# A change to a kernel

A Trainium2 kernel in raw Bass. Each change is traced through the code before it is run; then its result is given, and at the end why.

## The inputs

From the reference program:

~~~python
kernel_name = 'mk_vit_tower_postln_d1_tok_img1024_r4_b4d672'
~~~

The reference program's inputs, by name, type and shape:

~~~text
x: float32 [128, 3, 84, 84]
L0_tok_pixel_masks: float32 [4, 1, 168, 168]
L0_tok_conv_w: float32 [256, 3, 14, 14]
L0_tok_class_emb: float32 [256]
L0_tok_la_ln_q_g: float32 [256]
L0_tok_la_ln_q_b: float32 [256]
L0_tok_la_wq: float32 [256, 256]
L0_tok_la_ln_kv_g: float32 [256]
L0_tok_la_ln_kv_b: float32 [256]
L0_tok_la_wkv: float32 [256, 512]
L0_tok_la_proj_w: float32 [256, 256]
L0_tok_la_proj_b: float32 [256]
L0_tok_ga_ln_q_g: float32 [256]
L0_tok_ga_ln_q_b: float32 [256]
L0_tok_ga_wq: float32 [256, 256]
L0_tok_ga_ln_kv_g: float32 [256]
L0_tok_ga_ln_kv_b: float32 [256]
L0_tok_ga_wkv: float32 [256, 512]
L0_tok_ga_proj_w: float32 [256, 256]
L0_tok_ga_proj_b: float32 [256]
L0_tok_mod_w: float32 [256, 256]
L0_tok_mod_b: float32 [256]
L0_attn_Wq: float32 [256, 256]
L0_attn_bq: float32 [256]
L0_attn_Wk: float32 [256, 256]
L0_attn_bk: float32 [256]
L0_attn_Wv: float32 [256, 256]
L0_attn_bv: float32 [256]
L0_attn_rel_emb: float32 [16, 1023]
L0_ffn_W1: float32 [8, 256, 1024]
L0_ffn_b1: float32 [8, 1024]
L0_ffn_W2: float32 [8, 1024, 256]
L0_ffn_b2: float32 [8, 256]
L0_ffn_Wg: float32 [256, 8]
L0_ffn_bg: float32 [8]
~~~

## The kernel

This version passes the check below. Parts that the changes do not touch are left out, as marked.

~~~python
from contextlib import ExitStack
import concourse.bass as bass
from concourse import mybir
ALU = mybir.AluOpType
ACT = mybir.ActivationFunctionType
F32 = mybir.dt.float32
F32R = mybir.dt.float32r
U32 = mybir.dt.uint32
AX_X = mybir.AxisListType.X
EPS = 1e-5
def build(nc, x, conv_w, class_emb, q_g, q_b, wq, kv_g, kv_b, wkv, proj_w, proj_b, gq_g, gq_b, gwq,
          gkv_g, gkv_b, gwkv, gproj_w, gproj_b, mod_w, mod_b, aWq, abq, aWk, abk, aWv, abv, rel,
          W1, b1, W2, b2, Wg, bg, out):
    B, CIN, IMG, _ = x.shape
    C = conv_w.shape[0]
    PS = conv_w.shape[2]
    P = 128
    KC = C // P
    GRID = IMG // PS
    CS = 3
    NW = (GRID // CS) ** 2
    NP = CS * CS
    NT = NW * NP
    H8 = 8
    DH = C // H8
    T = NW + 1
    H16 = rel.shape[0]
    DK = C // H16
    E, _, HID = W1.shape
    J = HID // P
    assert B == P and C == 256 and GRID == 2 * CS and NW == 4 and E == 8
    LINES = CIN * PS
    CL = P // PS
    K = CL * PS
    NK = -(-LINES // CL)
    START = [min(k * CL, LINES - CL) for k in range(NK)]
    OVER = ((NK - 1) * CL - START[-1]) * PS
    CW = C + 2
    GROUPS = [(0, 3), (3, NK)]
    TOK = T * P
    HALF = TOK // 2
    BANKS = -(-T // 2)
    with ExitStack() as ctx:
        def sb(name, shape, dt=F32):
            return ctx.enter_context(nc.sbuf_tensor(name, shape, dt))
        def sem(name):
            return ctx.enter_context(nc.semaphore(name))
        psum = ctx.enter_context(nc.psum_tensor("psum", [P, 8, 512], F32))
        PATCH_BANK = (0, 1, 2)
        CONV_BANK = (3, 4)
        TURN_BANK = 5
        RESULT_BANK = (6, 7)
        HIDDEN_BANK = (0, 2)
        EXPERT_BANK = 4
        GATE_BANK = 7
# ... lines 56 to 59 left out
        wg_sb = sb("wg_sb", [P, KC, E])
        b2_sb = sb("b2_sb", [E, C])
        qkv_w = sb("qkv_w", [P, KC, 3 * C])
        rows_in = sb("rows_in", [E * J + 2 * KC, P])
# ... lines 64 to 67 left out
        row = {name: sb("row_" + name, [P, width]) for name, width in (
            ("q_g", C), ("q_b", C), ("proj_b", C), ("gkv_g", C), ("gkv_b", C), ("gproj_b", C), ("mod_b", C),
            ("class", C), ("qkv_b", 3 * C), ("bg", E))}
        rel_rows = sb("rel_rows", [P, H16, 2 * T - 1])
        conv_mean = sb("conv_mean", [P, 2, NK])
# ... lines 73 to 89 left out
        def sbt(name, shape, dt=F32):
            return tokenizer_memory.enter_context(nc.sbuf_tensor(name, shape, dt))
        lines = sbt("lines", [P, CS, LINES, IMG])
        patches = sbt("patches", [P, 3, LINES * PS])
        conv_hi = sbt("conv_hi", [P, NK, CW], F32R)
        conv_lo = sbt("conv_lo", [P, NK, CW], F32R)
# ... lines 96 to 103 left out
        wq_sb = sbt("wq_sb", [P, KC, C])
        proj_sb = sbt("proj_sb", [P, KC, C])
        gwkv_sb = sbt("gwkv_sb", [P, KC, 2 * C])
        gproj_sb = sbt("gproj_sb", [P, KC, C])
        mod_sb = sbt("mod_sb", [P, KC, C])
        kv_bias = sbt("kv_bias", [P, 2 * C])
# ... lines 110 to 119 left out
        agg = sbt("agg", [P, C])
        kvln = sbt("kvln", [P, C])
        gagg = sbt("gagg", [P, C])
        junk = sbt("junk", [P, C])
        work = sbt("work", [P, C])
        start_memory = ExitStack()
        def sbs(name, shape, dt=F32):
            return start_memory.enter_context(nc.sbuf_tensor(name, shape, dt))
        conv_raw = sbs("conv_raw", [P, KC, LINES * PS])
        conv_f = sbs("conv_f", [P, NK, CW])
        wkv_raw = sbs("wkv_raw", [P, KC, 2 * C])
        kvb_wide = sbs("kvb_wide", [P, KC, P])
        gwq_sb = sbs("gwq_sb", [P, KC, C])
        row["gq_g"] = sbs("row_gq_g", [P, C])
        row["gq_b"] = sbs("row_gq_b", [P, C])
        class_ln = sbs("class_ln", [P, C])
        start_memory.close()
        prod = sbt("prod", [P, NP, C])
        gkv_sb = sbt("gkv_sb", [P, NW, 2 * C])
# ... lines 139 to 158 left out
        gates = sb("gates", [P, T, E])
        gates_t = sb("gates_t", [E, T, P])
        acc = sb("acc", [P, T, C])
        h_f = sb("h_f", [P, 2, TOK])
        h_hi = sb("h_hi", [P, 2, TOK], F32R)
        h_lo = sb("h_lo", [P, 2, TOK], F32R)
        fin = sb("fin", [P, T, C])
        first_loaded = sem("first_loaded")
        early_loaded = sem("early_loaded")
        late_loaded = sem("late_loaded")
        lines_loaded = [sem(f"lines_loaded_{r}") for r in range(CS)]
        w1_loaded = sem("w1_loaded")
        w2_loaded = sem("w2_loaded")
        stored = sem("stored")
        ident_made = sem("ident_made")
        consts_made = sem("consts_made")
        conv_w_turned = sem("conv_w_turned")
        conv_w_centred = sem("conv_w_centred")
        conv_w_split = sem("conv_w_split")
        cols_turned = sem("cols_turned")
        cols_copied = sem("cols_copied")
        kvb_widened = sem("kvb_widened")
        kv_bias_made = sem("kv_bias_made")
        kv_bias_copied = sem("kv_bias_copied")
        wkv_split = sem("wkv_split")
        patches_gathered = sem("patches_gathered")
        patch_turned = sem("patch_turned")
        patch_hi_done = sem("patch_hi_done")
        patch_lo_done = sem("patch_lo_done")
# ... lines 188 to 235 left out
        RED, QUERY, SCORE, WEIGH, SUM, PROJ, LOCAL, MOD, GKV, TOKEN, GSCORE, QKV, QKVB = (
            10, 11, 13, 16, 18, 21, 23, 24, 25, 26, 27, 27, 29)
        CLASSQ = 6
        GATT = NP * (NW - 1) + GSCORE + 1
        CLASSO = GATT + 2
        SPLIT0 = NT + 2
        STEPS = CLASSO + 6
        def extras(s):
            found = [(kind, w) for w in range(NW) for kind, at in
                     (("query", QUERY), ("proj", PROJ), ("mod", MOD), ("gkv", GKV), ("qkv", QKV))
                     if s == NP * w + at]
            if s == CLASSQ:
                found.append(("gquery", 0))
            if s == CLASSO:
                found.append(("gproj", 0))
            if s == CLASSO + 3:
                found.append(("qkv", NW))
            return found
# ... lines 254 to 266 left out
        def copied(kind, w, part=0):
            return result_order.index((kind, w, part)) + 1
        def slot_of(t):
            w, n = divmod(t, NP)
            return n // CS, ((w % 2) * CS + n % CS) * PS
        VAR_ORDER = [found for s in range(STEPS) for found in
# ... lines 273 to 276 left out
        POW_ORDER = VAR_ORDER
        LATE = 26
        POOL_ROWS = 2
        DVE_ORDER = [2, 0, 3, 4, 1]
        def attention_product(eng, half, i, b):
            if half == 0:
                return eng.tensor_tensor(att_prod[:, b], akv[:, :, 0:C],
                                         aq[:, i, :].unsqueeze(1).broadcast_to([P, T, C]), ALU.mult)
            return eng.tensor_tensor(att_prod[:, b].rearrange("p j (h d) -> p j h d", h=H16),
                                     akv[:, :, C:2 * C].rearrange("p j (h d) -> p j h d", h=H16),
                                     att_s[:, 1, i].rearrange("p h j -> p j h").unsqueeze(3).broadcast_to(
                                         [P, T, H16, DK]), ALU.mult)
        block = ctx.enter_context(nc.Block())
        @block.sync
        def _(sp):
            rows_of = x.rearrange("b c (r k) x -> r b c (k x)", k=PS)
            def load_lines(hy, r):
                sp.dma_start(lines[:, r].rearrange("p (c k) x -> p c (k x)", c=CIN),
                             rows_of[hy * CS + r]).then_inc(lines_loaded[r], 16)
            load_lines(0, 0)
            load_lines(0, 1)
            load_lines(0, 2)
            for r in range(CS):
                sp.wait_ge(patches_gathered, NP + CS * r + CS)
                load_lines(1, r)
            sp.wait_ge(patches_gathered, NT)
            sp.dma_start(w1_raw[:], W1[0].rearrange("(k p) h -> p k h", p=P)).then_inc(w1_loaded, 16)
            sp.dma_start(w2_raw[:], W2[0].rearrange("(j p) c -> p j c", p=P)).then_inc(w2_loaded, 16)
            w1_rows = W1.rearrange("e (k p) h -> e p k h", p=P)
            w2_rows = W2.rearrange("e (j p) c -> e p j c", p=P)
            with sp.Fori(1, E) as e:
                sp.wait_ge(w_lo_done, J * e - J // 2)
                sp.dma_start(w1_raw[:], w1_rows[bass.ds(e, 1)].rearrange("e p k h -> (e p) k h")
                             ).then_inc(w1_loaded, 16)
                sp.wait_ge(w_lo_done, J * e)
                sp.dma_start(w2_raw[:], w2_rows[bass.ds(e, 1)].rearrange("e p j c -> (e p) j c")
                             ).then_inc(w2_loaded, 16)
            for i in range(T):
                sp.wait_ge(fin_done, i + 1)
                sp.dma_start(out[:, i, :], fin[:, i, :]).then_inc(stored, 16)
            sp.wait_ge(stored, 16 * T)
        def piece(j):
            if j < J // 2:
                k, h = divmod(j, J // 2 // KC)
                wide = HID * KC // (J // 2)
                cut = slice(h * wide, (h + 1) * wide)
                return w1_raw[:, k, cut], lambda u: w1_hi[u][:, k, cut], lambda u: w1_lo[u][:, k, cut]
            a = (j - J // 2) * 2
            return w2_raw[:, a:a + 2, :], lambda u: w2_hi[u][:, a:a + 2, :], lambda u: w2_lo[u][:, a:a + 2, :]
        @block.scalar
        def _(act):
            def load(dst, src, which):
                act.dma_start(dst, src).then_inc(which, 16)
            def broadcast(name, src):
                load(row[name][:], src.partition_broadcast(P), late_loaded)
            load(conv_raw[:], conv_w.rearrange("(h o) c y x -> o h (c y x)", o=P), first_loaded)
            load(rows_in[0:E * J], b1.rearrange("e (j p) -> (e j) p", p=P), early_loaded)
            load(rows_in[E * J:E * J + KC], kv_g.rearrange("(k p) -> k p", p=P), early_loaded)
            load(rows_in[E * J + KC:E * J + 2 * KC], kv_b.rearrange("(k p) -> k p", p=P), early_loaded)
            load(wkv_raw[:], wkv.rearrange("(k p) n -> p k n", p=P), early_loaded)
            for name, src in (("class", class_emb), ("gq_g", gq_g), ("gq_b", gq_b), ("q_g", q_g), ("q_b", q_b),
                              ("proj_b", proj_b), ("gkv_g", gkv_g), ("gkv_b", gkv_b), ("gproj_b", gproj_b),
                              ("mod_b", mod_b), ("bg", bg)):
                broadcast(name, src)
            for n, src in enumerate((abq, abk, abv)):
                load(row["qkv_b"][:, n * C:(n + 1) * C], src.partition_broadcast(P), late_loaded)
            load(rel_rows[:], rel[:, 0:2 * T - 1].partition_broadcast(P), late_loaded)
            for dst, src in ((wq_sb[:], wq), (gwq_sb[:], gwq), (proj_sb[:], proj_w), (gwkv_sb[:], gwkv),
                             (mod_sb[:], mod_w), (gproj_sb[:], gproj_w), (qkv_w[:, :, 0:C], aWq),
                             (qkv_w[:, :, C:2 * C], aWk), (qkv_w[:, :, 2 * C:3 * C], aWv), (wg_sb[:], Wg)):
                load(dst, src.rearrange("(k p) n -> p k n", p=P), late_loaded)
            load(b2_sb[:], b2, late_loaded)
            act.wait_ge(cols_turned, 1)
            nc.scalar.activation(cols[:], psum[:, RESULT_BANK[0], 0:E * J + 2 * KC], ACT.Copy).then_inc(cols_copied, 1)
            act.wait_ge(kv_bias_made, 1)
            nc.scalar.activation(kv_bias[:], psum[:, RESULT_BANK[1], :], ACT.Copy).then_inc(kv_bias_copied, 1)
            def patch_highs(t):
                if t >= 2:
                    act.wait_ge(conv_done, t - 1)
                for g, (a, b) in enumerate(GROUPS):
                    act.wait_ge(patch_turned, 2 * t + g + 1)
                    nc.scalar.activation(patch_hi[0:K, t % 2, a:b, :],
                                         psum[0:K, PATCH_BANK[(2 * t + g) % 3], 0:(b - a) * P],
                                         ACT.Copy).then_inc(patch_hi_done, 1)
            def copy_centred(t):
                act.wait_ge(conv_done, t + 1)
                if t >= 3:
                    act.wait_ge(turned, turn_order.index(("kv", t - 3)) + 1)
                    act.wait_ge(sumsq_done, t - 2)
                    act.wait_ge(red_summed, t - 2)
                nc.scalar.activation(cen[:, t % 3, :], psum[:, CONV_BANK[t % 2], 0:CW], ACT.Copy).then_inc(cen_copied, 1)
            def copy_turned(item):
                i = turn_order.index(item)
                act.wait_ge(turned, i + 1)
                if item[0] == "kv":
                    dst = turn_hi[:, item[1] % 2, :]
                else:
                    dst = turn_f[:, plain_turns[i] % 3, :]
                nc.scalar.activation(dst, psum[:, TURN_BANK, 0:C], ACT.Copy).then_inc(turn_copied, 1)
            def copy_result(kind, w, part):
                i = result_order.index((kind, w, part))
                act.wait_ge(projected, i + 1)
                src = psum[:, RESULT_BANK[i % 2], :]
                if kind == "kv":
                    v, n = divmod(w, NP)
                    if v >= 2 and n == 0:
                        act.wait_ge(agg_done, v - 1)
                        act.wait_ge(pool_weighed, v - 1)
                    nc.scalar.activation(kv[:, v % 2, n, :], src, ACT.Copy).then_inc(result_copied, 1)
                elif kind == "query":
                    nc.scalar.activation(q_sb[:, w % 2, :], src[:, 0:C], ACT.Copy, scale=C ** -0.5
                                         ).then_inc(result_copied, 1)
                elif kind == "gquery":
                    nc.scalar.activation(gq_sb[:], src[:, 0:C], ACT.Copy, scale=C ** -0.5).then_inc(result_copied, 1)
                elif kind == "gkv":
                    nc.scalar.activation(gkv_sb[:, w, :], src, ACT.Copy).then_inc(result_copied, 1)
                elif kind == "qkv":
                    dst = qkv_res[:, 0:2 * C] if part == 0 else qkv_res[:, 2 * C:3 * C]
                    if w >= 1:
                        act.wait_ge(qkv_done, w)
                    nc.scalar.activation(dst, src[:, 0:dst.shape[1]], ACT.Copy).then_inc(result_copied, 1)
                else:
                    nc.scalar.activation(res[:, ("proj", "mod", "gproj").index(kind), :], src[:, 0:C],
                                         ACT.Copy).then_inc(result_copied, 1)
            for s in range(STEPS):
                if s < NT:
                    patch_highs(s)
                if 0 <= s - 2 < NT:
                    copy_turned(("kv", s - 2))
                if 0 <= s - 1 < NT:
                    copy_centred(s - 1)
                if 0 <= s - 2 < NT:
                    copy_result("kv", s - 2, 0)
                for kind, w in extras(s - 1):
                    copy_result(kind, w, 0)
                    if kind == "qkv":
                        copy_result(kind, w, 1)
                for item in extras(s):
                    copy_turned(item)
                for w in range(NW):
                    if s == NP * w + SCORE + 2:
                        act.wait_ge(shifted, w + 1)
                        nc.scalar.activation(score[:, 2], score[:, 1], ACT.Exp).then_inc(exp_done, 1)
                if SPLIT0 <= s < SPLIT0 + J:
                    j = s - SPLIT0
                    act.wait_ge(w1_loaded if j < J // 2 else w2_loaded, 16)
                    raw, hi, _ = piece(j)
                    nc.scalar.activation(hi(0), raw, ACT.Copy).then_inc(w_hi_done, 1)
                if s == GATT:
                    act.wait_ge(shifted, NW + 1)
                    nc.scalar.activation(gscore[:, 2], gscore[:, 1], ACT.Exp).then_inc(exp_done, 1)
            act.wait_ge(shifted, NW + 2)
            nc.scalar.activation(att_s[:, 2], att_s[:, 1], ACT.Exp).then_inc(exp_done, 1)
            for i in range(T):
                act.wait_ge(xt_turned, i + 1)
                nc.scalar.activation(xt_f[:, :, i * P:(i + 1) * P],
                                     psum[:, RESULT_BANK[i % 2], 0:C].rearrange("p (k t) -> p k t", k=KC),
                                     ACT.Copy).then_inc(xt_copied, 1)
            act.wait_ge(shifted, NW + 3)
            nc.scalar.activation(g8[:, 2], g8[:, 1], ACT.Exp).then_inc(exp_done, 1)
            act.wait_ge(shifted, NW + 4)
            nc.scalar.activation(gt[:, 6], gt[:, 5], ACT.Exp).then_inc(exp_done, 1)
            def relu(e, j):
                act.wait_ge(hidden_done, J * e + j + 1)
                if j >= 2:
                    act.wait_ge(h_split, J * e + j - 1)
                b = HIDDEN_BANK[j % 2]
                nc.scalar.activation(h_f[:, j % 2, :].rearrange("p (a t) -> p a t", a=2),
                                     psum[:, b:b + 2, 0:HALF], ACT.Relu,
                                     bias=b1_cols[:, bass.ds(e, 1), j]).then_inc(relu_done, 1)
            def split_high(e, u, j):
                raw, hi, _ = piece(j)
                if j == 0:
                    act.wait_ge(w1_loaded, 16 * e + 16)
                if j == J // 2:
                    act.wait_ge(w2_loaded, 16 * e + 16)
                nc.scalar.activation(hi(u), raw, ACT.Copy).then_inc(w_hi_done, 1)
            def expert(e, u, more):
                for j in range(J):
                    relu(e, j)
                    if more:
                        split_high(e + 1, 1 - u, j)
# ... lines 459 to 462 left out
            expert(E - 1, 1, False)
        @block.tensor
        def _(pe):
            pe.wait_ge(ident_made, 1)
            pe.wait_ge(first_loaded, 16)
            for k in range(NK):
                for h in range(KC):
                    last = nc.tensor.transpose(psum[0:K, k, h * P:(h + 1) * P],
                                               conv_raw[:, h, START[k] * PS:START[k] * PS + K], ident[:])
                last.then_inc(conv_w_turned, 1)
            pe.wait_ge(early_loaded, 16 * 4)
            n = E * J + 2 * KC
            nc.tensor.transpose(psum[:, RESULT_BANK[0], 0:n], rows_in[:], ident[0:n, 0:n]).then_inc(cols_turned, 1)
            def kv_bias_product():
                pe.wait_ge(kvb_widened, 1)
                for k in range(KC):
                    last = nc.tensor.matmul(psum[:, RESULT_BANK[1], :], kvb_wide[:, k, :], wkv_raw[:, k, :],
                                            start=(k == 0), stop=(k == KC - 1))
                last.then_inc(kv_bias_made, 1)
            def turn_patches(t):
                pe.wait_ge(patches_gathered, t + 1)
                for g, (a, b) in enumerate(GROUPS):
                    bank = PATCH_BANK[(2 * t + g) % 3]
                    if 2 * t + g < 3:
                        pe.wait_ge(conv_w_centred, 2 * t + g + 1)
                    else:
                        pe.wait_ge(patch_lo_done, 2 * t + g - 2)
                    for k in range(a, b):
                        last = nc.tensor.transpose(psum[0:K, bank, (k - a) * P:(k - a + 1) * P],
                                                   patches[:, t % 3, START[k] * PS:START[k] * PS + K], ident[:])
                    last.then_inc(patch_turned, 1)
            def convolve(t):
                pe.wait_ge(patch_lo_done, 2 * t + 2)
                if t == 0:
                    pe.wait_ge(conv_w_split, 1)
                if t >= 2:
                    pe.wait_ge(cen_copied, t - 1)
                dst = psum[:, CONV_BANK[t % 2], 0:CW]
                passes = [(p, w) for k in range(NK) for p, w in
                          ((patch_hi[0:K, t % 2, k, :], conv_hi[0:K, k, :]),
                           (patch_hi[0:K, t % 2, k, :], conv_lo[0:K, k, :]),
                           (patch_lo[0:K, t % 2, k, :], conv_hi[0:K, k, :]))]
                for m, (p, w) in enumerate(passes):
                    last = nc.tensor.matmul(dst, p, w, start=(m == 0), stop=(m == len(passes) - 1))
                last.then_inc(conv_done, 1)
            def turn(item):
                i = turn_order.index(item)
# ... lines 510 to 538 left out
                for k in range(KC):
                    last = nc.tensor.transpose(psum[:, TURN_BANK, k * P:(k + 1) * P],
                                               src[:, k * P:(k + 1) * P], ident[:])
                last.then_inc(turned, 1)
            def project(kind, w, part):
                i = result_order.index((kind, w, part))
# ... lines 545 to 550 left out
                else:
                    pe.wait_ge(kv_bias_copied, 1)
                bank = RESULT_BANK[i % 2]
                if kind == "kv":
# ... lines 555 to 565 left out
                    wt, width = {"query": (wq_sb[:], C), "proj": (proj_sb[:], C), "mod": (mod_sb[:], C),
                                 "gkv": (gwkv_sb[:], 2 * C), "gquery": (gwq_sb[:], C), "gproj": (gproj_sb[:], C),
                                 "qkv": (qkv_w[:, :, 0:2 * C] if part == 0 else qkv_w[:, :, 2 * C:3 * C],
                                         2 * C if part == 0 else C)}[kind]
                    passes = [(turn_f[:, b, k * P:(k + 1) * P], wt[:, k, :]) for k in range(KC)]
                for m, (p, m_w) in enumerate(passes):
                    last = nc.tensor.matmul(psum[:, bank, 0:width], p, m_w, start=(m == 0),
                                            stop=(m == len(passes) - 1))
                last.then_inc(projected, 1)
            kv_bias_product()
            for s in range(STEPS):
                if s < NT:
                    turn_patches(s)
                if s == CLASSQ:
                    pe.wait_ge(late_loaded, 16 * LATE)
                if 0 <= s - 2 < NT:
                    turn(("kv", s - 2))
                if 0 <= s - 1 < NT:
                    convolve(s - 1)
                if 0 <= s - 2 < NT:
                    project("kv", s - 2, 0)
                for kind, w in extras(s - 1):
                    project(kind, w, 0)
# ... lines 589 to 592 left out
            for i in range(T):
# ... lines 594 to 596 left out
                for k in range(KC):
                    last = nc.tensor.transpose(psum[:, RESULT_BANK[i % 2], k * P:(k + 1) * P],
                                               h1[:, i, k * P:(k + 1) * P], ident[:])
                last.then_inc(xt_turned, 1)
            pe.wait_ge(xt_copied, T)
            for i in range(T):
                for k in range(KC):
                    last = nc.tensor.matmul(psum[:, GATE_BANK, i * E:(i + 1) * E],
                                            xt_f[:, k, i * P:(i + 1) * P], wg_sb[:, k, :],
                                            start=(k == 0), stop=(k == KC - 1))
            last.then_inc(gate_scored, 1)
            pe.wait_ge(xt_split, 2)
            def hidden(e, u, j):
# ... lines 610 to 616 left out
                for m, (w, xt) in enumerate(passes):
                    for a in range(2):
                        last = nc.tensor.matmul(psum[:, b + a, 0:HALF], w, xt[:, a * HALF:(a + 1) * HALF],
                                                start=(m == 0), stop=(m == len(passes) - 1))
                last.then_inc(hidden_done, 1)
            def outer(e, u, j):
                pe.wait_ge(h_split, J * e + j + 1)
                if j == 0:
                    pe.wait_ge(w_lo_done, J * e + J)
                for i in range(T):
# ... lines 627 to 632 left out
                    for m, (h, w) in enumerate(passes):
                        last = nc.tensor.matmul(dst, h, w, start=(j == 0 and m == 0 and i % 2 == 0),
                                                stop=(j == J - 1 and m == 2), skip_group_check=True)
                last.then_inc(hidden_used, 1)
            def turn_gates(tiles):
                for i in tiles:
                    last = nc.tensor.transpose(psum[0:E, GATE_BANK, (i % 4) * P:(i % 4 + 1) * P], gates[:, i, :],
                                               ident[:])
                last.then_inc(gates_turned, 1)
            def second_bias(tiles):
                for i in tiles:
                    last = nc.tensor.matmul(psum[:, GATE_BANK, (i % 2) * C:(i % 2 + 1) * C], gates_t[:, i, :],
                                            b2_sb[:], start=True, stop=True, skip_group_check=True)
                last.then_inc(gate_bias_done, 1)
            def beside(j):
                if j == 1:
# ... lines 649 to 653 left out
                if j in (5, 6, 7):
# ... lines 655 to 658 left out
                    second_bias(range(2 * (j - 5), min(2 * (j - 5) + 2, T)))
            def expert(e, u, more=True, beside=lambda j: None):
                for j in range(1, J):
                    hidden(e, u, j)
                    outer(e, u, j - 1)
                    beside(j)
                if more:
                    pe.wait_ge(w_lo_done, J * e + J + J // 2)
                    hidden(e + 1, 1 - u, 0)
                outer(e, u, J - 1)
# ... lines 669 to 676 left out
        def _(pool):
            chain = [0]
            def link(ins):
                chain[0] += 1
                ins.then_inc(pool_chain, 1)
                pool.wait_ge(pool_chain, chain[0])
# ... lines 683 to 688 left out
            nc.gpsimd.tensor_copy(iota8[:], iota8i[:]).then_inc(consts_made, 1)
            def power(dst, src, done):
                nc.gpsimd.tensor_tensor(dst, src, minus_half[:, 0:src.shape[1]], ALU.pow).then_inc(done, 1)
            def sum_reduced(t):
                w, n = divmod(t, NP)
                pool.wait_ge(cen_copied, t + 1)
                if n == 0:
                    nc.gpsimd.tensor_copy(redsum[:, w % 2, :], cen[:, t % 3, :]).then_inc(red_summed, 1)
                else:
                    pool.wait_ge(red_summed, t)
                    nc.gpsimd.tensor_tensor(redsum[:, w % 2, :], redsum[:, w % 2, :], cen[:, t % 3, :], ALU.add
                                            ).then_inc(red_summed, 1)
            def gather_patches(t):
                r, col = slot_of(t)
                w, n = divmod(t, NP)
                if n % CS == 0:
                    pool.wait_ge(lines_loaded[r], 16 * (w // 2 + 1))
                if t >= 3:
                    pool.wait_ge(patch_turned, 2 * (t - 2))
                nc.gpsimd.tensor_scalar(patches[:, t % 3, :].rearrange("p (l x) -> p l x", x=PS),
                                        lines[:, r, :, col:col + PS], 1.0, 0.0, ALU.mult, ALU.add
                                        ).then_inc(patches_gathered, 1)
            pool.wait_ge(cols_copied, 1)
            for k in range(KC):
                last = nc.gpsimd.tensor_copy(kvb_wide[:, k, :], kvb_cols[:, k:k + 1].broadcast_to([P, P]))
            last.then_inc(kvb_widened, 1)
            gather_patches(0)
            for s in range(STEPS):
                if s + 1 < NT:
                    gather_patches(s + 1)
                if 0 <= s - 1 < NT:
                    sum_reduced(s - 1)
                for w in range(NW):
                    at = s - NP * w
                    if at == RED:
                        pool.wait_ge(var_done, VAR_ORDER.index(("red", w)) + 1)
# ... lines 725 to 729 left out
                        if w == 0:
                            pool.wait_ge(late_loaded, 16 * LATE)
                        nc.gpsimd.tensor_tensor(redp[:, w % 2, :], redp[:, w % 2, :], row["proj_b"][:], ALU.add
                                                ).then_inc(redp_done, 1)
# ... lines 734 to 751 left out
                if s == CLASSQ - 1:
                    pool.wait_ge(var_done, VAR_ORDER.index(("class", 0)) + 1)
                    power(rs[:, NW:T], ve[:, NW:T], rstd_done)
                if SPLIT0 <= s < SPLIT0 + J:
                    j = s - SPLIT0
                    raw, hi, lo = piece(j)
                    pool.wait_ge(w_hi_done, j + 1)
                    nc.gpsimd.tensor_tensor(lo(0), raw, hi(0).bitcast(F32), ALU.subtract).then_inc(w_lo_done, 1)
            for half in (0, 1):
                if half == 1:
# ... lines 762 to 772 left out
        @block.vector
        def _(dve):
            chain = [0]
            def link(ins):
                chain[0] += 1
                return ins.then_inc(dve_chain, 1)
            def settle():
                dve.wait_ge(dve_chain, chain[0])
            V = nc.vector
            for k in range(NK):
                dve.wait_ge(conv_w_turned, k + 1)
                link(V.tensor_reduce(conv_mean[0:K, 0, k:k + 1], psum[0:K, k, 0:C], AX_X, ALU.add))
                settle()
                link(V.tensor_scalar(conv_mean[0:K, 1, k:k + 1], conv_mean[0:K, 0, k:k + 1], 1.0 / C, None, ALU.mult))
                settle()
                link(V.tensor_copy(conv_f[0:K, k, C:CW], conv_mean[0:K, 1, k:k + 1].broadcast_to([K, 2])))
                V.tensor_scalar(conv_f[0:K, k, 0:C], psum[0:K, k, 0:C], conv_mean[0:K, 1, k:k + 1], None,
                                ALU.subtract).then_inc(conv_w_centred, 1)
            settle()
            dve.wait_ge(conv_w_centred, NK)
            if OVER:
                link(V.memset(conv_f[0:OVER, NK - 1, :], 0.0))
                settle()
            link(V.tensor_copy(conv_hi[0:K], conv_f[0:K]))
            settle()
            V.tensor_tensor(conv_lo[0:K], conv_f[0:K], conv_hi[0:K].bitcast(F32), ALU.subtract
                            ).then_inc(conv_w_split, 1)
            def split_wkv():
                dve.wait_ge(cols_copied, 1)
                for k in range(KC):
                    link(V.tensor_scalar(wkv_hi[:, k, :], wkv_raw[:, k, :], kvg_cols[:, k:k + 1], None, ALU.mult))
                settle()
                for k in range(KC):
                    last = V.scalar_tensor_tensor(out=wkv_lo[:, k, :], in0=wkv_raw[:, k, :], scalar=kvg_cols[:, k:k + 1],
                                                  in1=wkv_hi[:, k, :].bitcast(F32), op0=ALU.mult, op1=ALU.subtract)
                last.then_inc(wkv_split, 1)
            def patch_lows(t):
                for g, (a, b) in enumerate(GROUPS):
                    dve.wait_ge(patch_hi_done, 2 * t + g + 1)
                    V.tensor_tensor(patch_lo[0:K, t % 2, a:b, :],
                                    psum[0:K, PATCH_BANK[(2 * t + g) % 3], 0:(b - a) * P].rearrange(
                                        "p (k t) -> p k t", t=P),
                                    patch_hi[0:K, t % 2, a:b, :].bitcast(F32), ALU.subtract).then_inc(patch_lo_done, 1)
            def turn_low(t):
                dve.wait_ge(turn_copied, turn_order.index(("kv", t)) + 1)
                V.tensor_tensor(turn_lo[:, t % 2, :], psum[:, TURN_BANK, 0:C], turn_hi[:, t % 2, :].bitcast(F32),
                                ALU.subtract).then_inc(turn_lo_done, 1)
            def square_sum(t):
                w, n = divmod(t, NP)
                dve.wait_ge(cen_copied, t + 1)
                if t >= 1:
                    dve.wait_ge(sumsq_done, t)
                c = cen[:, t % 3, 0:C]
                V.tensor_tensor_reduce(junk[:], c, c, 1.0, 0.0, ALU.mult, ALU.add,
                                       sumsq[:, w, n:n + 1]).then_inc(sumsq_done, 1)
            def layer_norm_stats(src, i):
                link(V.bn_stats(bn[:, i, :], src))
                settle()
                link(V.bn_aggr(mv[:, i, :], bn[:, i, :]))
                settle()
                V.tensor_scalar(ve[:, i:i + 1], mv[:, i, 1:2], EPS, None, ALU.add).then_inc(var_done, 1)
            def layer_norm(dst, src, i, gain, bias, done):
                link(V.tensor_scalar(work[:], src, mv[:, i, 0:1], rs[:, i:i + 1], ALU.subtract, ALU.mult))
                settle()
                link(V.tensor_tensor(work[:], work[:], gain, ALU.mult))
                settle()
                V.tensor_tensor(dst, work[:], bias, ALU.add).then_inc(done, 1)
            def reduced_query(w):
                dve.wait_ge(rstd_done, POW_ORDER.index(("red", w)) + 1)
                link(V.tensor_scalar(work[:], redsum[:, w % 2, 0:C], 1.0 / NP, rstd[:, w, NP:NP + 1], ALU.mult, ALU.mult))
                settle()
                link(V.tensor_tensor(work[:], work[:], row["q_g"][:], ALU.mult))
                settle()
                V.tensor_tensor(redln[:], work[:], row["q_b"][:], ALU.add).then_inc(redln_done, 1)
            def heads(ap):
                return ap.rearrange("p n (h d) -> p n h d", h=H8)
            def score_products(w, c):
                n = slice(3 * c, 3 * c + 3)
                if c == 2:
                    dve.wait_ge(pool_scored, w + 1)
                else:
                    link(V.tensor_tensor(prod[:, n, :], kv[:, w % 2, n, 0:C],
                                         q_sb[:, w % 2, :].unsqueeze(1).broadcast_to([P, 3, C]), ALU.mult))
                    settle()
                link(V.tensor_reduce(score[:, 0, n, :], heads(prod[:, n, :]), AX_X, ALU.add))
            def softmax_shift(w):
                by_patch = rstd[:, w, 0:NP].unsqueeze(2).broadcast_to([P, NP, H8])
                settle()
                link(V.tensor_tensor(score[:, 0], score[:, 0], by_patch, ALU.mult))
                settle()
                link(V.tensor_tensor(score[:, 0], score[:, 0], qbk[:].unsqueeze(1).broadcast_to([P, NP, H8]), ALU.add))
                settle()
                link(V.tensor_reduce(stat8[:, 0, :], score[:, 0].rearrange("p n h -> p h n"), AX_X, ALU.max))
                settle()
                V.tensor_tensor(score[:, 1], score[:, 0], stat8[:, 0, :].unsqueeze(1).broadcast_to([P, NP, H8]),
                                ALU.subtract).then_inc(shifted, 1)
            def softmax_weights(w):
                dve.wait_ge(exp_done, w + 1)
                link(V.tensor_reduce(stat8[:, 1, :], score[:, 2].rearrange("p n h -> p h n"), AX_X, ALU.add))
                settle()
                link(V.reciprocal(stat8[:, 2, :], stat8[:, 1, :]))
                settle()
                link(V.tensor_tensor(probe[:, 0], score[:, 2],
                                     stat8[:, 2, :].unsqueeze(1).broadcast_to([P, NP, H8]), ALU.mult))
                settle()
                V.tensor_tensor(probe[:, 1], probe[:, 0], rstd[:, w, 0:NP].unsqueeze(2).broadcast_to([P, NP, H8]),
                                ALU.mult).then_inc(probs_done, 1)
            def weigh_values(w, c):
                n = slice(3 * c, 3 * c + 3)
                dve.wait_ge(probs_done, w + 1)
                link(V.tensor_tensor(heads(prod[:, n, :]), heads(kv[:, w % 2, n, C:2 * C]),
                                     probe[:, 1, n, :].unsqueeze(3).broadcast_to([P, 3, H8, DH]), ALU.mult))
            def sum_values(w, part):
                cut = slice(part * C // 2, (part + 1) * C // 2)
                settle()
                dve.wait_ge(pool_weighed, w + 1)
                link(V.tensor_reduce(agg[:, cut], prod[:, :, cut].rearrange("p n c -> p c n"), AX_X, ALU.add))
                if part == 1:
                    settle()
                    V.tensor_tensor(agg[:], agg[:], kv_bias[:, C:2 * C], ALU.add).then_inc(agg_done, 1)
            def take_qkv(w):
                dve.wait_ge(result_copied, copied("qkv", w, 1))
                V.tensor_tensor(aq[:, w, :], qkv_res[:, 0:C], row["qkv_b"][:, 0:C], ALU.add)
                V.tensor_tensor(akv[:, T - 1 - w, :], qkv_res[:, C:3 * C], row["qkv_b"][:, C:3 * C], ALU.add
                                ).then_inc(qkv_done, 1)
            for s in range(STEPS):
# ... lines 899 to 906 left out
                if s == CLASSQ - 1:
                    dve.wait_ge(late_loaded, 16 * LATE)
                    layer_norm_stats(row["class"][:], NW)
                if s == CLASSQ:
                    dve.wait_ge(rstd_done, POW_ORDER.index(("class", 0)) + 1)
                    layer_norm(class_ln[:], row["class"][:], NW, row["gq_g"][:], row["gq_b"][:], class_ln_done)
                for w in range(NW):
# ... lines 914 to 925 left out
                    if at == SCORE:
                        dve.wait_ge(result_copied, copied("query", w))
                        if w == 0:
                            dve.wait_ge(kv_bias_copied, 1)
                        link(V.tensor_tensor(work[:], q_sb[:, w % 2, :], kv_bias[:, 0:C], ALU.mult))
                        settle()
# ... lines 932 to 956 left out
                    if at == TOKEN:
                        dve.wait_ge(result_copied, copied("mod", w))
                        V.tensor_tensor(hs[:, w, :], res[:, 1, :], row["mod_b"][:], ALU.add).then_inc(token_done, 1)
                    if at == GSCORE:
                        dve.wait_ge(result_copied, copied("gkv", w))
# ... lines 962 to 967 left out
                if s == GATT:
# ... lines 969 to 971 left out
                    V.tensor_tensor(gscore[:, 1], gscore[:, 0], gstat[:, 0, :].unsqueeze(1).broadcast_to([P, NW, H8]),
                                    ALU.subtract).then_inc(shifted, 1)
                    dve.wait_ge(exp_done, NW + 1)
                    link(V.tensor_reduce(gstat[:, 1, :], gscore[:, 2].rearrange("p n h -> p h n"), AX_X, ALU.add))
# ... lines 976 to 986 left out
                if s == CLASSO + 2:
                    dve.wait_ge(result_copied, copied("gproj", 0))
                    link(V.tensor_tensor(work[:], res[:, 2, :], row["gproj_b"][:], ALU.add))
                    settle()
                    V.tensor_tensor(hs[:, NW, :], work[:], row["class"][:], ALU.add).then_inc(token_done, 1)
                if s == CLASSO + 5:
                    take_qkv(NW)
# ... lines 994 to 1039 left out
            def normalise(src, dst, which, done):
                for i in range(T):
                    link(V.bn_stats(bn[:, i, :], src[:, i, :]))
                settle()
                for i in range(T):
                    link(V.bn_aggr(mv[:, i, :], bn[:, i, :]))
                settle()
                V.tensor_scalar(ve[:], mv[:, :, 1], EPS, None, ALU.add).then_inc(var_done, 1)
                dve.wait_ge(rstd_done, POW_ORDER.index(which) + 1)
                for i in range(T):
                    V.tensor_scalar(dst[:, i, :], src[:, i, :], mv[:, i, 0:1], rs[:, i:i + 1], ALU.subtract, ALU.mult
                                    ).then_inc(done, 1)
# ... lines 1052 to 1099 left out
            def split_hidden(e, j, first=False):
                dve.wait_ge(relu_done, J * e + j + 1)
                if j != 1 and not (j == 0 and first):
                    dve.wait_ge(hidden_used, J * e + j - 1)
                V.tensor_copy(h_hi[:, j % 2, :], h_f[:, j % 2, :]).then_inc(h_hi_done, 1)
                dve.wait_ge(h_hi_done, J * e + j + 1)
                V.tensor_tensor(h_lo[:, j % 2, :], h_f[:, j % 2, :], h_hi[:, j % 2, :].bitcast(F32), ALU.subtract
                                ).then_inc(h_split, 1)
            def split_low(e, u, j):
                raw, hi, lo = piece(j)
                dve.wait_ge(w_hi_done, J * e + j + 1)
                V.tensor_tensor(lo(u), raw, hi(u).bitcast(F32), ALU.subtract).then_inc(w_lo_done, 1)
            def add_expert(e):
                dve.wait_ge(hidden_used, J * e + J)
                dve.wait_ge(acc_ready, BANKS * e + BANKS)
                for i in range(T):
                    last = V.scalar_tensor_tensor(out=acc[:, i, :],
                                                  in0=psum[:, EXPERT_BANK + i // 2, (i % 2) * C:(i % 2 + 1) * C],
                                                  scalar=gates[:, i, bass.ds(e, 1)], in1=acc[:, i, :],
                                                  op0=ALU.mult, op1=ALU.add)
                    if i % 2 == 1 or i == T - 1:
                        last.then_inc(acc_ready, 1)
# ... lines 1122 to 1136 left out
            def expert(e, u, more=True, beside=lambda j: None):
                if more:
                    split_low(e + 1, 1 - u, 0)
                for j in range(1, J):
                    split_hidden(e, j)
                    if more:
                        split_low(e + 1, 1 - u, j)
                    beside(j)
                if more:
                    split_hidden(e + 1, 0)
                beside(J)
                add_expert(e)
# ... lines 1149 to 1156 left out
_INS = [
# ... lines 1158 to 1164 left out
_OUT_SHAPE = (128, 5, 256)
def kernel(**inputs):
# ... lines 1167 to 1173 left out
    for name in _INS:
        a = _np.ascontiguousarray(inputs[name])
        arrays[f"in_{name}_dram"] = a
        args.append(nc.dram_tensor(f"in_{name}_dram", a.shape, _mybir.dt.from_np(a.dtype), kind="ExternalInput").ap())
    args.append(nc.dram_tensor("out_0_dram", _OUT_SHAPE, _mybir.dt.float32, kind="ExternalOutput").ap())
# ... lines 1179 to 1182 left out
~~~

## The check

Each version is built for the chip and then run in the instruction-level simulator with its race detector on. The run must end, and the outputs must be finite and agree with the reference within bounds. A version can fail by a data race, a semaphore race, a deadlock, NaN or inf, wrong values, a read of memory that it has not written, or a refusal by the build. The simulator fills memory that was never written with NaN and refuses most reads of bytes that still belong to an earlier tile.

## Change 1, to the kernel above

~~~diff
--- before.py
+++ after.py
@@ -126,7 +126,6 @@
         def sbs(name, shape, dt=F32):
             return start_memory.enter_context(nc.sbuf_tensor(name, shape, dt))
         conv_raw = sbs("conv_raw", [P, KC, LINES * PS])
-        conv_f = sbs("conv_f", [P, NK, CW])
         wkv_raw = sbs("wkv_raw", [P, KC, 2 * C])
         kvb_wide = sbs("kvb_wide", [P, KC, P])
         gwq_sb = sbs("gwq_sb", [P, KC, C])
@@ -175,6 +174,8 @@
         conv_w_turned = sem("conv_w_turned")
         conv_w_centred = sem("conv_w_centred")
         conv_w_split = sem("conv_w_split")
+        conv_mean_made = sem("conv_mean_made")
+        conv_hi_done = sem("conv_hi_done")
         cols_turned = sem("cols_turned")
         cols_copied = sem("cols_copied")
         kvb_widened = sem("kvb_widened")
@@ -293,9 +294,28 @@
             def load_lines(hy, r):
                 sp.dma_start(lines[:, r].rearrange("p (c k) x -> p c (k x)", c=CIN),
                              rows_of[hy * CS + r]).then_inc(lines_loaded[r], 16)
+            def load(dst, src, which):
+                sp.dma_start(dst, src).then_inc(which, 16)
+            load(conv_raw[:], conv_w.rearrange("(h o) c y x -> o h (c y x)", o=P), first_loaded)
+            load(rows_in[0:E * J], b1.rearrange("e (j p) -> (e j) p", p=P), early_loaded)
+            load(rows_in[E * J:E * J + KC], kv_g.rearrange("(k p) -> k p", p=P), early_loaded)
+            load(rows_in[E * J + KC:E * J + 2 * KC], kv_b.rearrange("(k p) -> k p", p=P), early_loaded)
             load_lines(0, 0)
+            load(wkv_raw[:], wkv.rearrange("(k p) n -> p k n", p=P), early_loaded)
             load_lines(0, 1)
             load_lines(0, 2)
+            for name, src in (("class", class_emb), ("gq_g", gq_g), ("gq_b", gq_b), ("q_g", q_g), ("q_b", q_b),
+                              ("proj_b", proj_b), ("gkv_g", gkv_g), ("gkv_b", gkv_b), ("gproj_b", gproj_b),
+                              ("mod_b", mod_b), ("bg", bg)):
+                load(row[name][:], src.partition_broadcast(P), late_loaded)
+            for dst, src in ((gwq_sb[:], gwq), (wq_sb[:], wq), (proj_sb[:], proj_w), (gwkv_sb[:], gwkv),
+                             (mod_sb[:], mod_w), (gproj_sb[:], gproj_w), (qkv_w[:, :, 0:C], aWq),
+                             (qkv_w[:, :, C:2 * C], aWk), (qkv_w[:, :, 2 * C:3 * C], aWv), (wg_sb[:], Wg)):
+                load(dst, src.rearrange("(k p) n -> p k n", p=P), late_loaded)
+            for n, src in enumerate((abq, abk, abv)):
+                load(row["qkv_b"][:, n * C:(n + 1) * C], src.partition_broadcast(P), late_loaded)
+            load(rel_rows[:], rel[:, 0:2 * T - 1].partition_broadcast(P), late_loaded)
+            load(b2_sb[:], b2, late_loaded)
             for r in range(CS):
                 sp.wait_ge(patches_gathered, NP + CS * r + CS)
                 load_lines(1, r)
@@ -325,31 +345,12 @@
             return w2_raw[:, a:a + 2, :], lambda u: w2_hi[u][:, a:a + 2, :], lambda u: w2_lo[u][:, a:a + 2, :]
         @block.scalar
         def _(act):
-            def load(dst, src, which):
-                act.dma_start(dst, src).then_inc(which, 16)
-            def broadcast(name, src):
-                load(row[name][:], src.partition_broadcast(P), late_loaded)
-            load(conv_raw[:], conv_w.rearrange("(h o) c y x -> o h (c y x)", o=P), first_loaded)
-            load(rows_in[0:E * J], b1.rearrange("e (j p) -> (e j) p", p=P), early_loaded)
-            load(rows_in[E * J:E * J + KC], kv_g.rearrange("(k p) -> k p", p=P), early_loaded)
-            load(rows_in[E * J + KC:E * J + 2 * KC], kv_b.rearrange("(k p) -> k p", p=P), early_loaded)
-            load(wkv_raw[:], wkv.rearrange("(k p) n -> p k n", p=P), early_loaded)
-            for name, src in (("class", class_emb), ("gq_g", gq_g), ("gq_b", gq_b), ("q_g", q_g), ("q_b", q_b),
-                              ("proj_b", proj_b), ("gkv_g", gkv_g), ("gkv_b", gkv_b), ("gproj_b", gproj_b),
-                              ("mod_b", mod_b), ("bg", bg)):
-                broadcast(name, src)
-            for n, src in enumerate((abq, abk, abv)):
-                load(row["qkv_b"][:, n * C:(n + 1) * C], src.partition_broadcast(P), late_loaded)
-            load(rel_rows[:], rel[:, 0:2 * T - 1].partition_broadcast(P), late_loaded)
-            for dst, src in ((wq_sb[:], wq), (gwq_sb[:], gwq), (proj_sb[:], proj_w), (gwkv_sb[:], gwkv),
-                             (mod_sb[:], mod_w), (gproj_sb[:], gproj_w), (qkv_w[:, :, 0:C], aWq),
-                             (qkv_w[:, :, C:2 * C], aWk), (qkv_w[:, :, 2 * C:3 * C], aWv), (wg_sb[:], Wg)):
-                load(dst, src.rearrange("(k p) n -> p k n", p=P), late_loaded)
-            load(b2_sb[:], b2, late_loaded)
             act.wait_ge(cols_turned, 1)
             nc.scalar.activation(cols[:], psum[:, RESULT_BANK[0], 0:E * J + 2 * KC], ACT.Copy).then_inc(cols_copied, 1)
-            act.wait_ge(kv_bias_made, 1)
-            nc.scalar.activation(kv_bias[:], psum[:, RESULT_BANK[1], :], ACT.Copy).then_inc(kv_bias_copied, 1)
+            act.wait_ge(conv_mean_made, 1)
+            for k in range(NK):
+                nc.scalar.activation(conv_hi[0:K, k, 0:C], psum[0:K, k, 0:C], ACT.Identity,
+                                     bias=conv_mean[0:K, 1, k:k + 1]).then_inc(conv_hi_done, 1)
             def patch_highs(t):
                 if t >= 2:
                     act.wait_ge(conv_done, t - 1)
@@ -401,6 +402,9 @@
             for s in range(STEPS):
                 if s < NT:
                     patch_highs(s)
+                if s == 0:
+                    act.wait_ge(kv_bias_made, 1)
+                    nc.scalar.activation(kv_bias[:], psum[:, RESULT_BANK[1], :], ACT.Copy).then_inc(kv_bias_copied, 1)
                 if 0 <= s - 2 < NT:
                     copy_turned(("kv", s - 2))
                 if 0 <= s - 1 < NT:
@@ -469,12 +473,13 @@
                 for h in range(KC):
                     last = nc.tensor.transpose(psum[0:K, k, h * P:(h + 1) * P],
                                                conv_raw[:, h, START[k] * PS:START[k] * PS + K], ident[:])
-                last.then_inc(conv_w_turned, 1)
-            pe.wait_ge(early_loaded, 16 * 4)
+            last.then_inc(conv_w_turned, 1)
+            pe.wait_ge(early_loaded, 16 * 3)
             n = E * J + 2 * KC
             nc.tensor.transpose(psum[:, RESULT_BANK[0], 0:n], rows_in[:], ident[0:n, 0:n]).then_inc(cols_turned, 1)
             def kv_bias_product():
                 pe.wait_ge(kvb_widened, 1)
+                pe.wait_ge(early_loaded, 16 * 4)
                 for k in range(KC):
                     last = nc.tensor.matmul(psum[:, RESULT_BANK[1], :], kvb_wide[:, k, :], wkv_raw[:, k, :],
                                             start=(k == 0), stop=(k == KC - 1))
@@ -494,7 +499,7 @@
             def convolve(t):
                 pe.wait_ge(patch_lo_done, 2 * t + 2)
                 if t == 0:
-                    pe.wait_ge(conv_w_split, 1)
+                    pe.wait_ge(conv_w_split, 2)
                 if t >= 2:
                     pe.wait_ge(cen_copied, t - 1)
                 dst = psum[:, CONV_BANK[t % 2], 0:CW]
@@ -572,10 +577,11 @@
                     last = nc.tensor.matmul(psum[:, bank, 0:width], p, m_w, start=(m == 0),
                                             stop=(m == len(passes) - 1))
                 last.then_inc(projected, 1)
-            kv_bias_product()
             for s in range(STEPS):
                 if s < NT:
                     turn_patches(s)
+                if s == 0:
+                    kv_bias_product()
                 if s == CLASSQ:
                     pe.wait_ge(late_loaded, 16 * LATE)
                 if 0 <= s - 2 < NT:
@@ -708,11 +714,11 @@
                 nc.gpsimd.tensor_scalar(patches[:, t % 3, :].rearrange("p (l x) -> p l x", x=PS),
                                         lines[:, r, :, col:col + PS], 1.0, 0.0, ALU.mult, ALU.add
                                         ).then_inc(patches_gathered, 1)
+            gather_patches(0)
             pool.wait_ge(cols_copied, 1)
             for k in range(KC):
                 last = nc.gpsimd.tensor_copy(kvb_wide[:, k, :], kvb_cols[:, k:k + 1].broadcast_to([P, P]))
             last.then_inc(kvb_widened, 1)
-            gather_patches(0)
             for s in range(STEPS):
                 if s + 1 < NT:
                     gather_patches(s + 1)
@@ -779,24 +785,27 @@
             def settle():
                 dve.wait_ge(dve_chain, chain[0])
             V = nc.vector
+            dve.wait_ge(conv_w_turned, 1)
+            link(V.tensor_reduce(conv_mean[0:K, 0, :], psum[0:K, 0:NK, 0:C], AX_X, ALU.add))
+            settle()
+            V.tensor_scalar(conv_mean[0:K, 1, :], conv_mean[0:K, 0, :], -1.0 / C, None, ALU.mult
+                            ).then_inc(conv_mean_made, 1)
+            link(V.tensor_scalar(conv_mean[0:K, 0, :], conv_mean[0:K, 0, :], 1.0 / C, None, ALU.mult))
+            dve.wait_ge(conv_mean_made, 1)
+            settle()
+            mean_twice = conv_mean[0:K, 0, :].unsqueeze(2).broadcast_to([K, NK, 2])
+            link(V.tensor_copy(conv_hi[0:K, :, C:CW], mean_twice))
+            settle()
+            link(V.tensor_tensor(conv_lo[0:K, :, C:CW], mean_twice, conv_hi[0:K, :, C:CW].bitcast(F32), ALU.subtract))
             for k in range(NK):
-                dve.wait_ge(conv_w_turned, k + 1)
-                link(V.tensor_reduce(conv_mean[0:K, 0, k:k + 1], psum[0:K, k, 0:C], AX_X, ALU.add))
-                settle()
-                link(V.tensor_scalar(conv_mean[0:K, 1, k:k + 1], conv_mean[0:K, 0, k:k + 1], 1.0 / C, None, ALU.mult))
-                settle()
-                link(V.tensor_copy(conv_f[0:K, k, C:CW], conv_mean[0:K, 1, k:k + 1].broadcast_to([K, 2])))
-                V.tensor_scalar(conv_f[0:K, k, 0:C], psum[0:K, k, 0:C], conv_mean[0:K, 1, k:k + 1], None,
-                                ALU.subtract).then_inc(conv_w_centred, 1)
-            settle()
+                dve.wait_ge(conv_hi_done, k + 1)
+                V.scalar_tensor_tensor(out=conv_lo[0:K, k, 0:C], in0=psum[0:K, k, 0:C],
+                                       scalar=conv_mean[0:K, 1, k:k + 1], in1=conv_hi[0:K, k, 0:C].bitcast(F32),
+                                       op0=ALU.add, op1=ALU.subtract).then_inc(conv_w_centred, 1)
             dve.wait_ge(conv_w_centred, NK)
-            if OVER:
-                link(V.memset(conv_f[0:OVER, NK - 1, :], 0.0))
-                settle()
-            link(V.tensor_copy(conv_hi[0:K], conv_f[0:K]))
-            settle()
-            V.tensor_tensor(conv_lo[0:K], conv_f[0:K], conv_hi[0:K].bitcast(F32), ALU.subtract
-                            ).then_inc(conv_w_split, 1)
+            settle()
+            V.memset(conv_hi[0:OVER, NK - 1, :].bitcast(F32), 0.0).then_inc(conv_w_split, 1)
+            V.memset(conv_lo[0:OVER, NK - 1, :].bitcast(F32), 0.0).then_inc(conv_w_split, 1)
             def split_wkv():
                 dve.wait_ge(cols_copied, 1)
                 for k in range(KC):
~~~

### Trace

1. The hunks, in order.
 - `conv_f` leaves the start memory, so `wkv_raw`, `kvb_wide`, `gwq_sb`, the gq rows and `class_ln` move down.
 - New semaphores `conv_mean_made` and `conv_hi_done`.
 - All start loads move from the ACT queue to the SP queue, with `load_lines(0, 0)` between the `rows_in` loads and `wkv_raw`.
 - ACT loses the loads and makes `conv_hi[..., 0:C]` from PSUM banks 0..NK-1. The `kv_bias` copy moves to after `patch_highs(0)`.
 - PE: `conv_w_turned` is raised once. `early_loaded` is awaited at 48 before the `rows_in` transpose and at 64 in `kv_bias_product`. `conv_w_split` is awaited at 2. `kv_bias_product` follows `turn_patches(0)`.
 - Pool: `gather_patches(0)` precedes the `cols_copied` wait.
 - DVE: one reduction over all banks, then `conv_lo` by `scalar_tensor_tensor`, then two memsets.

2. Start memory. Could a lowered tile now meet `prod` or `gkv_sb` too early? `prod` takes 9*256*4 = 9216 bytes and `gkv_sb` takes 8192 after it. `wkv_raw` (4096 bytes) may now lie under `prod`, and `gwq_sb` under either. `wkv_raw` is last read by `split_wkv` and `kv_bias_product`. DVE first writes `prod` at `SCORE`, after `result_copied` for the query and after `kv_bias_copied`. `gwq_sb` is read by the gquery product issued at step 7; the gkv copy comes after step 25, through PE products issued later. The gq rows are read by DVE before `class_ln_done`. Pool's part of the score is left out, though its inputs are later query results. No early overlap appears.

3. Load counts. `late_loaded`: 11 rows, 10 weights, 3 qkv biases, `rel_rows` and `b2_sb` give 26 = `LATE`. The only printed waits are for 16*26, the total. `first_loaded` has one DMA and a wait of 16. Both close by count.

4. `early_loaded`. Four DMAs raise it by 16: b1, kv_g and kv_b into `rows_in`, then `wkv_raw`. All are issued by SP with no wait between them. Before, the one wait was `pe.wait_ge(early_loaded, 16 * 4)`, the full sum. Now `pe.wait_ge(early_loaded, 16 * 3)` precedes the transpose that reads `rows_in[:]`.
 Can the 48 be met by anything other than the first three? The total is 64, and `wkv_raw` contributes 16 of its own. Suppose b1, kv_g and `wkv_raw` finish first: 16+16+16 = 48 while kv_b is still in flight.
 Does the SP queue order them? The Trainium skill's DMA page says completion is not FIFO per issuing engine, and that a DMA using k engines has its remaining 16-k increments posted immediately. kv_g and kv_b have an outer dimension of KC = 2, so at most 2 engines carry each, and at least 14 of their increments arrive before data. `wkv_raw` has 128 partitions and adds up to 16 from its engines.
 An example: 16 from b1, 14 early ones from each of kv_g and kv_b, and 4 from `wkv_raw` make 48, with both small loads incomplete.
 Does `load_lines(0, 0)` between them order anything? It raises another semaphore and nothing waits on it before `wkv_raw` is issued. The same page warns of this case of two DMAs sharing one semaphore. So the wait at 48 can be met by different increments, and the read of `rows_in` is unordered with some of its writes.

5. The conv weights. PE writes banks 0..NK-1, and `last.then_inc(conv_w_turned, 1)` is attached to the last transpose; the Trainium skill's TensorE page has matmuls complete in program order. DVE reduces `psum[0:K, 0:NK, 0:C]` to `[K, NK]`, settles and writes the negative mean with `conv_mean_made`. ACT waits for that before reading any bank.
 For k=0, ACT writes `conv_hi` and raises `conv_hi_done` to 1; DVE then reads bank 0 while ACT may read bank 1. In the middle, k=2, DVE waits for 3. At k=NK-1 it waits for NK. DVE is never in a bank ACT still reads.
 PE rewrites banks 0, 1 and 2 after `conv_w_centred` 1, 2 and 3, each raised by the DVE read that followed ACT's. The cols transpose uses bank 6, apart from the conv banks provided NK is at most 6.

6. Operands and values. The `scalar_tensor_tensor` has one PSUM tensor input, one SBUF tensor input and an SBUF scalar; the VectorE limit of one PSUM tensor input holds. The Identity ACTIVATE with a per-partition bias gives x - mean; `conv_lo` is (x - mean) - hi, as before. Columns C:CW hold the positive mean: `conv_mean[..., 0, :]` is scaled by 1/C in place.
 The earlier reader of row 0 is awaited through `conv_mean_made` only after the in-place write is issued. Is that a hazard? ACT uses row 1 alone; of the two DVE instructions the read is issued first, with no wait between them; `settle()` covers the write before `mean_twice` is read. No stale input follows.

7. The final memsets. `dve.wait_ge(conv_w_centred, NK)` covers the products and, transitively, ACT's writes; `settle()` covers C:CW. Each memset raises `conv_w_split` by 1 and PE waits for 2, the total. `if OVER` is gone; with the shapes given OVER is (4*9 - 33)*14 = 42, so the memset is not empty. The Trainium skill does not say how the builder treats a zero written through `bitcast(F32)` into a float32r tile.

8. Deadlock. PE's `turn_patches(0)` needs `patches_gathered` 1, which Pool now raises before its `cols_copied` wait, and `conv_w_centred` 1. That chain needs ACT past `cols_turned`, already issued by PE. `patch_highs(0)` needs `patch_turned` 1 and 2, both from PE before `kv_bias_product`. That product needs `kvb_widened`, which follows `cols_copied`. ACT then copies `kv_bias`, and the projection at step 3 awaits `kv_bias_copied`. There is no cycle.

9. Weighing. The PSUM handover, the start memory and the new wait order hold. The partial wait of 48 out of 64 on `early_loaded` is the first fault PE reaches; it rests on four in-flight DMAs with no completion order. It should be reported as a semaphore race, the data race on `rows_in` being its consequence. The remaining doubts are whether the detector treats one queue as ordered, and the bitcast memsets. The forecast is a failure by semaphore race.

Verdict before the run: it fails with a semaphore race (chance of passing: 27 in 100).

### Result

The version failed with a semaphore race.

~~~text
SemaphoreRace: PE (I-1040) waits for semaphore $101 early_loaded >= 48, which can be met by SP (I-53) (incremented it to 16), SP (I-54) (incremented it to 32), SP (I-55) (incremented it to 48) and also by SP (I-54) (incremented it to 32), SP (I-55) (incremented it to 48), SP (I-57) (incremented it to 64): on hardware the wait may pass after either.
~~~

## Trying a fix

Step 4 found it: PE's 48 on `early_loaded` is reachable with I-57 (`wkv_raw`) replacing part of I-53 to I-55. `wkv_raw` needs its own semaphore, awaited in `kv_bias_product` and also in `split_wkv`, whose `cols_copied` wait no longer implies that `wkv_raw` has landed.

~~~diff
--- before.py
+++ after.py
@@ -165,4 +165,5 @@
         first_loaded = sem("first_loaded")
         early_loaded = sem("early_loaded")
+        wkv_loaded = sem("wkv_loaded")
         late_loaded = sem("late_loaded")
         lines_loaded = [sem(f"lines_loaded_{r}") for r in range(CS)]
@@ -302,5 +303,5 @@
             load(rows_in[E * J + KC:E * J + 2 * KC], kv_b.rearrange("(k p) -> k p", p=P), early_loaded)
             load_lines(0, 0)
-            load(wkv_raw[:], wkv.rearrange("(k p) n -> p k n", p=P), early_loaded)
+            load(wkv_raw[:], wkv.rearrange("(k p) n -> p k n", p=P), wkv_loaded)
             load_lines(0, 1)
             load_lines(0, 2)
@@ -480,5 +481,5 @@
             def kv_bias_product():
                 pe.wait_ge(kvb_widened, 1)
-                pe.wait_ge(early_loaded, 16 * 4)
+                pe.wait_ge(wkv_loaded, 16)
                 for k in range(KC):
                     last = nc.tensor.matmul(psum[:, RESULT_BANK[1], :], kvb_wide[:, k, :], wkv_raw[:, k, :],
@@ -809,4 +810,5 @@
             def split_wkv():
                 dve.wait_ge(cols_copied, 1)
+                dve.wait_ge(wkv_loaded, 16)
                 for k in range(KC):
                     link(V.tensor_scalar(wkv_hi[:, k, :], wkv_raw[:, k, :], kvg_cols[:, k:k + 1], None, ALU.mult))
~~~

Only the three `rows_in` loads now raise `early_loaded`, so 48 is its full sum; `wkv_loaded` has one load and a full wait of 16 on both reading engines. No new cycle arises, because SP issues that load without waiting. One more semaphore is taken from the pool. The remaining risks are a reader of the moved start memory in left-out lines and the memsets through `bitcast(F32)`; the build has already accepted the latter, so a pass is likely. Chance of passing: 85 in 100.

The patched version passed the check.

The run confirms that `early_loaded`, now raised only by the three `rows_in` loads, meets 48 only when all three have completed. The patch cures the fault and keeps the early transpose, the SP loads and the later `kv_bias_product`; it costs one semaphore. No run tested the added wait in `split_wkv` alone, so its need is not proven. The patched version was not run on a chip.

## Why change 1 failed

The deciding rule is in the Trainium skill's DMA page: completion is not FIFO per issuing engine, so two in-flight DMAs on one semaphore can let a wait below their sum pass early. On a chip the transpose could therefore read stale `rows_in` and spoil `cols`.

In the passing kernel PE waited for the whole total before that transpose, which only all four loads can meet. Through `cols_copied` the same wait also covered `wkv_raw` for `split_wkv`.

The trace in hindsight. The forecast was right, and step 4 decided it. Its example recounts, 16+14+14+4 = 48. Step 2 names `split_wkv` as a reader of `wkv_raw` but never asks which wait covers that read once `cols_copied` stands for 48; the patched version adds one. Step 8 leans on the partly left-out `project`. The patched version keeps both `bitcast(F32)` memsets and passes, which settles step 7's doubt for build and simulator.

To carry over. When a wait on a semaphore shared by in-flight DMAs is lowered below the total, check whether a load that the wait does not count can fill it. It cannot if its increment is ordered after the wait, or after the increments that the wait counts. Then recheck every engine whose earlier wait covered that load only transitively.
